# A change to a kernel

A Trainium2 kernel in raw Bass. Each change is traced through the code before it is run; then its result is given, and at the end why.

## The inputs

The reference program's inputs, by name, type and shape:

~~~text
x: float32 [8, 128, 128]
ctx_768: float32 [8, 128, 96]
mask_BxS_bf1: bool [8, 128]
mask_BxS2_bf1: bool [8, 128]
mask_BxS2_bk0: bool [8, 128]
L0_attn_Wq: float32 [128, 1024]
L0_attn_Wk: float32 [128, 1024]
L0_attn_Wv: float32 [128, 1024]
L0_attn_Wo: float32 [1024, 128]
L0_xattn_Wq: float32 [128, 512]
L0_xattn_Wk: float32 [96, 512]
L0_xattn_Wv: float32 [96, 512]
L0_xattn_Wout: float32 [512, 128]
L0_xattn_bout: float32 [128]
L0_ffn_router_w: float32 [8, 128]
L0_ffn_w1: float32 [8, 128, 512]
L0_ffn_b1: float32 [8, 512]
L0_ffn_w2: float32 [8, 512, 128]
L0_ffn_b2: float32 [8, 128]
L1_attn_Wq: float32 [16, 128, 64]
L1_attn_Wk: float32 [16, 128, 64]
L1_attn_Wv: float32 [16, 128, 64]
L1_attn_proj_w: float32 [128, 1024]
L1_attn_proj_b: float32 [128]
L1_xattn_Wq: float32 [128, 128]
L1_xattn_Wk: float32 [96, 128]
L1_xattn_Wv: float32 [96, 128]
L1_xattn_W_film_in: float32 [128, 256]
L1_xattn_b_film_in: float32 [256]
L1_xattn_W_film_out: float32 [128, 256]
L1_xattn_b_film_out: float32 [256]
L1_xattn_g_norm_in: float32 [128]
L1_xattn_b_norm_in: float32 [128]
L1_xattn_g_norm_out: float32 [128]
L1_xattn_b_norm_out: float32 [128]
L1_xattn_g_ffn: float32 [128]
L1_xattn_b_ffn: float32 [128]
L1_xattn_W1: float32 [128, 512]
L1_xattn_b1: float32 [512]
L1_xattn_W2: float32 [512, 128]
L1_xattn_b2: float32 [128]
L1_xattn_log_dt: float32 [128]
L1_xattn_A_re: float32 [128, 64]
L1_xattn_A_im: float32 [128, 64]
L1_xattn_C_re: float32 [128, 64]
L1_xattn_C_im: float32 [128, 64]
L1_xattn_D_skip: float32 [128]
L1_xattn_mod_gate: float32 []
L1_ffn_wqkv: float32 [2, 128, 1536]
L1_ffn_q_scale: float32 [2, 64]
L1_ffn_k_scale: float32 [2, 64]
L1_ffn_wo: float32 [2, 512, 128]
L1_ffn_ln_g: float32 [2, 128]
L1_ffn_ln_b: float32 [2, 128]
L1_ffn_w1: float32 [2, 128, 682]
L1_ffn_b1: float32 [2, 682]
L1_ffn_w2: float32 [2, 341, 128]
L1_ffn_b2: float32 [2, 128]
L2_attn_Wq: float32 [128, 128]
L2_attn_bq: float32 [128]
L2_attn_Wk: float32 [128, 128]
L2_attn_bk: float32 [128]
L2_attn_Wv: float32 [128, 128]
L2_attn_bv: float32 [128]
L2_attn_Wo: float32 [128, 128]
L2_attn_bo: float32 [128]
L2_attn_rel_k_emb: float32 [257, 8]
L2_attn_rel_v_emb: float32 [257, 8]
L2_xattn_Wq: float32 [128, 128]
L2_xattn_Wk: float32 [96, 128]
L2_xattn_Wv: float32 [96, 128]
L2_xattn_Wo: float32 [128, 128]
L2_ffn_gate_w: float32 [128, 8]
L2_ffn_w1: float32 [8, 128, 512]
L2_ffn_w2: float32 [8, 512, 128]
L3_attn_Wq_down: float32 [128, 1024]
L3_attn_Wk_down: float32 [128, 1024]
L3_attn_Wv_down: float32 [128, 1024]
L3_attn_Wq_up_c: float32 [64, 4]
L3_attn_Wq_up_e: float32 [64, 4]
L3_attn_Wk_up_c: float32 [64, 4]
L3_attn_Wk_up_e: float32 [64, 4]
L3_attn_Wv_up: float32 [64, 8]
L3_attn_Wc: float32 [128, 128]
L3_xattn_ln_x_g: float32 [96]
L3_xattn_ln_x_b: float32 [96]
L3_xattn_ln_l_g: float32 [128]
L3_xattn_ln_l_b: float32 [128]
L3_xattn_qn_g: float32 [64]
L3_xattn_kn_g: float32 [64]
L3_xattn_Wq: float32 [128, 128]
L3_xattn_Wkv: float32 [256, 96]
L3_xattn_Wlkv: float32 [256, 128]
L3_xattn_Wo: float32 [128, 128]
L3_xattn_bo: float32 [128]
L3_ffn_w_g: float32 [128, 8]
L3_ffn_c_fc: float32 [8, 128, 512]
L3_ffn_c_proj: float32 [8, 512, 128]
~~~

## The kernel

This version passes the check below. Parts that the changes do not touch are left out, as marked.

~~~python
import itertools
from contextlib import ExitStack
import numpy as np
import concourse.bass as bass
from concourse import mybir
LAYERS = (0, 1, 2, 3, 4, 5, 6, 7, 8, 9, 10, 11)
ALU = mybir.AluOpType
ACT = mybir.ActivationFunctionType
F32 = mybir.dt.float32
BF16 = mybir.dt.bfloat16
AX_X = mybir.AxisListType.X
ds = bass.ds
P = 128
B = 8
# ... lines 15 to 17 left out
BANK = 512
# ... lines 19 to 21 left out
    def __init__(self, sem, names, base=0):
        self.sem, self.names, self.now, self.base = sem, list(names), 0, base
# ... lines 24 to 42 left out
    def at(self, name, it=0):
        place = self.names.index(name)
        if isinstance(it, int) and it == self.last_turn:
            place -= sum(n in self.left_out for n in self.names[:place])
        return (it + 1) * len(self.names) + (self.base + place + 1)
# ... lines 48 to 59 left out
    def count(self, name):
        if name not in self.counts:
            self.counts[name] = Count(self.sem(name))
        self.counts[name].base = self.counts[name].raised
        return self.counts[name]
    def loop_marks(self, name, names, loops):
        count = self.count(name)
# ... lines 67 to 77 left out
        for _ in range(n):
# ... lines 79 to 81 left out
        for _ in range(n):
# ... lines 83 to 93 left out
        self.tensor, self.at = tensor, 0
# ... lines 95 to 106 left out
def layer_l0_xattn(core, tag, w):
    nc, ps, norm = core.nc, core.ps, NormInBlock(core, ready=2)
    next_norm = NormInBlock(core, earlier=norm)
    H, K = 8, 64
    CH = H * K // P
# ... lines 112 to 123 left out
    (ones_set, x_out, biased, filled, emptied, scores, tops, shifted, turned, exped, valued, inverse, normed, added) = (
        core.count(n) for n in (
            "ones_set", "x_out", "x_biased", "bank_filled", "bank_emptied", "attn_scores", "attn_tops", "attn_shifted",
            "attn_turned", "attn_exped", "attn_valued", "attn_inverse", "attn_normed", "attn_added"))
    TURNS = range(-1, B + 2)
    first = [("k", 0, 0), ("q", 0, 0), ("q", 0, 1)] + [("k", 0, i) for i in range(1, CH)]
# ... lines 130 to 306 left out
        self.sem, self.raised, self.base = sem, 0, 0
    def up(self, by=1):
        self.raised += by
        return by
    def at(self, n, by=1):
        return self.base + (n + 1) * by
class NormInBlock:
    EVENTS = ("stats", "aggr", "eps", "rstd", "xn", "turned")
    def __init__(self, core, src=None, out=None, earlier=None, ready=0):
        self.core, self.nc, self.ready = core, core.nc, ready
# ... lines 317 to 331 left out
        nc, core, half = self.nc, self.core, B // 2
# ... lines 333 to 342 left out
        core, half = self.core, B // 2
# ... lines 344 to 356 left out
        core, half = self.core, B // 2
# ... lines 358 to 369 left out
class SmallHeads:
# ... lines 371 to 373 left out
    def __init__(self, core, c, wo, more=None, o=None):
        self.core, self.nc, self.wo = core, core.nc, wo
# ... lines 376 to 436 left out
    def pe_back(self, pe, b, bank):
# ... lines 438 to 440 left out
        t.then_inc(self.back.sem, self.back.up())
# ... lines 442 to 482 left out
    def dve_norm(self, dve, b, bank):
        dve.wait_ge(self.back.sem, self.back.at(b))
# ... lines 485 to 530 left out
def layer_l2_xattn(core, tag, w):
    nc, ps, norm = core.nc, core.ps, NormInBlock(core, ready=1)
# ... lines 533 to 538 left out
        core.count(n) for n in ("ones_set", "keys_made", "values_made", "keys_out", "keys_read",
                                                "keys_out1", "values_out", "x_out", "queries_made", "queries_out"))
    keys_dve = core.count("moved")
    half = lambda h: slice(h * BANK, h * BANK + BANK)
    made = lambda bank: ps[bank][:, :].rearrange("p (b h d) -> p b h d", b=4, h=16)
    with nc.Block(tag, no_gpsimd_drain=True) as block:
# ... lines 545 to 594 left out
        def _(act):
# ... lines 596 to 607 left out
            for h in range(2):
                act.wait_ge(values_made.sem, values_made.at(h))
                nc.scalar.copy(sm.values_in(h), made(2 + h)).then_inc(values_out.sem, values_out.up())
# ... lines 611 to 632 left out
def layer_l3_attn(core, tag, w):
    nc, ps, norm = core.nc, core.ps, NormInBlock(core, ready=1)
    ahead = NormTwice(core, core.xn, earlier=norm)
    c = Carve(core.scratch)
    down = [w.take(8, P) for _ in range(3)]
# ... lines 638 to 643 left out
    (ones_set, eff_made, eff_out, x_out, made, rotated, k_summed, q_summed, keys_out, values_made, values_out) = (
        core.count(n) for n in ("ones_set", "eff_made", "eff_out", "x_out", "made", "rotated",
                                                "k_summed", "q_summed", "keys_out", "values_made", "values_out"))
# ... lines 647 to 651 left out
    with nc.Block(tag, no_gpsimd_drain=True) as block:
# ... lines 653 to 671 left out
        def _(pe):
            def effective(n):
                width = (32, 32, 16)[n]
# ... lines 675 to 678 left out
            def project(h, n):
                nc.tensor.matmul(ps[MADE_BANKS[h][n]][:, :], ORDER[n], core.xnT[:, half(h)], start=True, stop=True) \
                    .then_inc(made.sem, made.up())
# ... lines 682 to 761 left out
        def _(dve):
            norm.dve(dve)
            def rotate(h, n):
                name, table = (("k", cos), ("ks", sin), ("q", cos), ("qs", sin))[n]
                dve.wait_ge(made.sem, made.at(4 * h + n))
# ... lines 767 to 792 left out
class Route:
    BANK_OF_SCORES = 7
    def __init__(self, core, tag, c, w):
        self.core, self.nc, self.tag = core, core.nc, tag
# ... lines 797 to 799 left out
        self.picks, self.before = [c.take(B, 8) for _ in range(2)], [c.take(B, 8) for _ in range(2)]
# ... lines 801 to 803 left out
        at = 64 * n
# ... lines 805 to 807 left out
    def pe(self, pe):
        for b in range(B):
            mm = self.nc.tensor.matmul(self.scores()[:, b * 8:(b + 1) * 8], self.core.xnT[:, b * P:(b + 1) * P], self.wr,
                                       start=True, stop=True)
        mm.then_inc(self.scored.sem, self.scored.up())
# ... lines 813 to 837 left out
class RouteToPlaces(Route):
    CAP = int(2 * 1.25 * B * P // 8)
    CAP += CAP % 2
    FIRST, LAST = 2, 7
    TILES = -(-(LAST - FIRST) * CAP // P)
# ... lines 843 to 857 left out
        self.spots, self.row, self.given = c.take(2 * B, n), c.take(2 * B), c.take(2 * B)
        self.cleared, self.placed, self.sourced = (core.count(f"route_{n}") for n in ("cleared", "chosen", "gates"))
# ... lines 860 to 864 left out
    def pe_counts(self, pe, k):
# ... lines 866 to 868 left out
        mm = nc.tensor.matmul(counts, ones, self.before[k].rearrange("p b e -> p (b e)"), start=False, stop=(k == 0))
        if k == 1:
            mm = nc.tensor.matmul(self.by_batch(counts), ones, self.before[0][:, B - 1:B, :].broadcast_to([P, B, 8]),
                                  start=False, stop=True)
        mm.then_inc(self.counted.sem, self.counted.up())
# ... lines 874 to 919 left out
    def dve_given(self, dve):
# ... lines 921 to 924 left out
        nc.vector.tensor_reduce(self.given, self.spots, AX_X, ALU.add).then_inc(self.sourced.sem, self.sourced.up())
def expert_beside(buffer, width, e):
    at = width + 2 * BANK * e
    return buffer[:, at:at + BANK], buffer[:, at + BANK:at + 2 * BANK]
def mixture(core, tag, c, buffer, w1, w2, act_func, route, aside=None):
    nc, ps, x, norm = core.nc, core.ps, core.x, NormInBlock(core, ready=2)
    other = None if aside is None else NormInBlock(core, aside, aside, earlier=norm)
    ahead = NormInBlock(core, earlier=norm if other is None else other)
    E, HC = 8, 4
    UNITS, COUNTS_AT, ASIDE_AT = 2 * E, 2, 4
    UP_BANKS, Y_BANKS = (0, 1, 2, 3), (4, 5, 6)
    beside = [expert_beside(buffer, core.width[tag], e) for e in range(2)]
    wa, wb = [a for a, _ in beside], [b.rearrange("p (c d) -> p c d", c=HC) for _, b in beside]
    hT = [c.take(HC, BANK) for _ in range(2)]
    half = lambda h: slice(h * BANK, h * BANK + BANK)
    x_out, up_made, up_out, down_made, added = (core.count(n) for n in (
        "x_out", "expert_up", "expert_act", "expert_down", "expert_added"))
    loads = [core.count(f"expert_weights{s}") for s in range(2)]
    with nc.Block(tag, no_gpsimd_drain=True) as block:
        @block.sync
        def _(sp):
            for e in range(2, E):
                sp.wait_ge(down_made.sem, down_made.at(2 * (e - 2) + 1))
                load = loads[e % 2]
                sp.dma_start(wa[e % 2], w1[e]).then_inc(load.sem, load.up(16))
                sp.dma_start(wb[e % 2].rearrange("p c d -> p (c d)"), w2[e]).then_inc(load.sem, load.up(16))
# ... lines 951 to 960 left out
        def _(pe):
            def up(u):
                e, h = u // 2, u % 2
                if h == 0 and e < 2:
                    pe.wait_ge(core.expert_ahead[e], 32 * (EXPERTS_AHEAD.index(tag) + 1))
                elif h == 0:
                    pe.wait_ge(loads[e % 2].sem, loads[e % 2].at(e // 2 - 1, 32))
                for i in range(HC):
                    if u > 0:
                        pe.wait_ge(up_out.sem, up_out.at((u - 1) * HC + i))
                    nc.tensor.matmul(ps[UP_BANKS[i]][:, :], wa[e % 2][:, i * P:(i + 1) * P], core.xnT[:, half(h)],
                                     start=True, stop=True).then_inc(up_made.sem, up_made.up())
            def down(u):
                e, h = u // 2, u % 2
                pe.wait_ge(up_out.sem, up_out.at(u * HC + HC - 1))
                if u >= 3:
                    pe.wait_ge(added.sem, added.at(u - 3))
                for t in range(4):
                    for i in range(HC):
                        mm = nc.tensor.matmul(ps[Y_BANKS[u % 3]][:, t * P:(t + 1) * P], hT[h][:, i, t * P:(t + 1) * P],
                                              wb[e % 2][:, i, :], start=(i == 0), stop=(i == HC - 1))
                mm.then_inc(down_made.sem, down_made.up())
# ... lines 983 to 989 left out
            for u in range(1, UNITS + 1):
                if u < UNITS:
                    up(u)
                if u == COUNTS_AT:
                    route.pe_counts(pe)
                if u > 0:
                    down(u - 1)
            core.keep_clock(UP_BANKS[0], 1)
        @block.scalar
        def _(act):
            act.wait_ge(norm.turned.sem, norm.half(norm.turned, 0))
            nc.scalar.copy(core.xnT[:, half(0)], ps[Y_BANKS[0]][:, :]).then_inc(x_out.sem, x_out.up())
            core.load_table(act_func)
            for u in range(UNITS):
                if u == 1:
                    core.load_table(ACT.Exp)
                    route.act(act)
                    core.load_table(act_func)
                if u >= 2:
                    act.wait_ge(down_made.sem, down_made.at(u - 2))
                for i in range(HC):
                    act.wait_ge(up_made.sem, up_made.at(u * HC + i))
                    nc.scalar.activation(hT[u % 2][:, i, :], ps[UP_BANKS[i]][:, :], act_func) \
                        .then_inc(up_out.sem, up_out.up())
        @block.vector
        def _(dve):
# ... lines 1016 to 1018 left out
            nc.vector.tensor_copy(core.xnT[:, half(1)], ps[Y_BANKS[1]][:, :]).then_inc(x_out.sem, x_out.up())
            route.dve(dve)
            dve.wait_ge(route.done.sem, route.done.at(0))
            for u in range(UNITS):
                if u == ASIDE_AT and other is not None:
                    other.dve(dve)
                dve.wait_ge(down_made.sem, down_made.at(u))
                if u >= 2:
                    dve.wait_ge(added.sem, added.at(u - 2))
                for t in range(4):
                    b = u % 2 * 4 + t
                    v = nc.vector.scalar_tensor_tensor(
                        out=x[:, b, :], in0=ps[Y_BANKS[u % 3]][:, t * P:(t + 1) * P],
                        scalar=route.gates[:, u // 2, b:b + 1], in1=x[:, b, :], op0=ALU.mult, op1=ALU.add)
# ... lines 1033 to 1036 left out
def pe_logits(core, pe, tag, wr, done):
    pe.wait_ge(*core.w_loaded[tag])
    for b in range(B):
        mm = core.nc.tensor.matmul(core.ps[0][:, b * 8:(b + 1) * 8], core.xnT[:, b * P:(b + 1) * P], wr,
                                   start=True, stop=True)
    mm.then_inc(done.sem, done.up())
# ... lines 1043 to 1070 left out
def layer_l3_ffn(core, tag, w, w1, w2):
    nc, ps, x, norm = core.nc, core.ps, core.x, NormInBlock(core, out=core.rows[:, :, 0:D], ready=2)
    E, HC = 8, 4
    c = Carve(core.scratch)
    route = RouteToPlaces(core, tag, c, w)
    CAP, FIRST, LAST, TILES = route.CAP, route.FIRST, route.LAST, route.TILES
    dense = lambda experts: [(e, h) for e in experts for h in range(2)]
    jobs = dense(range(FIRST)) + [(LAST, 0)] + [(e, None) for e in range(FIRST, LAST)] + [(LAST, 1)]
    A, Z = 2 * FIRST + 1, 2 * FIRST + 1 + LAST - FIRST
    UP_BANKS, Y_BANKS = (0, 1, 2, 3), (4, 5, 6)
    TURN_BANKS = (7, Y_BANKS[A % 3], 7, 7)
    HALF = P // 2
    wa_rest, wb_rest = c.take(E - 2, HC * P), c.take(E - 2, HC, D)
    beside = [expert_beside(w.tensor, core.width[tag], e) for e in range(2)]
    wa = [a for a, _ in beside] + [wa_rest[:, e, :] for e in range(E - 2)]
    wb = [b.rearrange("p (c d) -> p c d", c=HC) for _, b in beside] + [wb_rest[:, e] for e in range(E - 2)]
    hT = [c.take(HC, BANK) for _ in range(2)]
    taken, takenT = c.take(TILES, D + 1), c.take(TILES * P)
    made, back, sent = c.take(TILES, D), c.take(2 * B, D), c.take(TILES)
    assert c.at <= SCRATCH - B * (D + 1)
    half = lambda h: slice(h * BANK, h * BANK + BANK)
    flat = lambda ap: ap.rearrange("p a b -> p (a b)")
    groups = [slice(g, min(g + 4, TILES)) for g in range(0, TILES, 4)]
    x_out, up_made, up_out, down_made, added, filled, emptied = (core.count(n) for n in (
        "x_out", "expert_up", "expert_act", "expert_down", "expert_added", "bank_filled", "bank_emptied"))
    load, summed = core.count("experts_loaded"), core.count("rows_summed")
# ... lines 1097 to 1103 stand in the diff
        t = s * CAP // P
        if s % 2:
            return [(0, HALF, t, HALF), (HALF, P, t + 1, 0), (HALF + P, P, t + 2, 0)]
        return [(0, P, t, 0), (P, P, t + 1, 0), (2 * P, HALF, t + 2, 0)]
    with nc.Block(tag, no_gpsimd_drain=True) as block:
        @block.sync
        def _(sp):
            for first, last in ((2, 5), (5, 8)):
                to, rest = slice(first - 2, last - 2), slice(first, last)
# ... lines 1113 to 1115 left out
            for n, count in enumerate((4, 4, 8)):
                sp.wait_ge(put[n].sem, put[n].at(0, 16 * count))
            for g, tiles in enumerate(groups):
                sp.dma_start(taken[:, tiles, :], core.taken_dram[tiles.start * P:tiles.stop * P, :]
                             .rearrange("(t p) d -> p t d", p=P)).then_inc(fetched[g].sem, fetched[g].up(16))
            sp.wait_ge(stored.sem, stored.at(0, 16 * TILES))
            for h in range(2):
                for k in range(2):
                    first = 1 + (B * k + 4 * h) * P
                    sp.dma_start(back[:, B * k + 4 * h:B * k + 4 * h + 4, :],
                                 core.made_dram[first:first + 4 * P, :].rearrange("(t p) d -> p t d", p=P)) \
                        .then_inc(returned[2 * h + k].sem, returned[2 * h + k].up(16))
            for h in range(2):
                four = slice(4 * h, 4 * h + 4)
                sp.wait_ge(summed.sem, summed.at(2 * h + 1))
                sp.dma_start(core.out[:, four, :], x[:, four, :]).then_inc(core.stored, 16)
        @block.gpsimd
        def _(pool):
            route.pool(pool)
# ... lines 1135 to 1137 left out
            nc.gpsimd.tensor_scalar(core.rows[:, :, D], route.tokens, 1.0, None, ALU.mult).then_inc(named.sem, named.up())
# ... lines 1139 to 1142 left out
            for k in range(2):
                pool.wait_ge(route.placed.sem, route.placed.at(k))
# ... lines 1145 to 1147 left out
                        pool.wait_ge(named_again.sem, named_again.at(b // 4))
                    to = put[2 if k else b // 4]
                    nc.gpsimd.indirect_dma_start(core.taken_dram, bass.IndirectOffsetOnAxis(core.places[:, n:n + 1], 0),
                                                 core.rows[:, b, :], None).then_inc(to.sem, to.up(16))
            pool.wait_ge(to_send.sem, to_send.at(0))
# ... lines 1153 to 1159 stand in the diff
        def _(pe):
            def up(j, chunks=range(HC)):
                e, h = jobs[j]
                if e < 2:
                    pe.wait_ge(core.expert_ahead[e], 32 * (EXPERTS_AHEAD.index(tag) + 1))
                else:
                    pe.wait_ge(load.sem, load.at(0, 64))
                tokens = takenT[:, (e - FIRST) * CAP:(e - FIRST) * CAP + CAP] if h is None else core.xnT[:, half(h)]
                for i in chunks:
                    if j > 0:
                        pe.wait_ge(up_out.sem, up_out.at((j - 1) * HC + i))
                    nc.tensor.matmul(ps[UP_BANKS[i]][:, 0:N(j)], wa[e][:, i * P:(i + 1) * P], tokens,
                                     start=True, stop=True).then_inc(up_made.sem, up_made.up())
            def down(j):
                e, h = jobs[j]
                pe.wait_ge(up_out.sem, up_out.at(j * HC + HC - 1))
                if j >= 3:
                    pe.wait_ge(added.sem, added.at(j - 3))
                for n, (t, width, _, part) in enumerate([(P * t, P, 0, 0) for t in range(4)] if h is not None else pieces(j)):
                    for i in range(HC):
# ... lines 1180 to 1185 stand in the diff
                if g == 0:
                    pe.wait_ge(route.done.sem, route.done.at(0))
                elif g == 1:
                    pe.wait_ge(added.sem, added.at(A - 3))
                else:
# ... lines 1191 to 1194 left out
            norm.pe(pe, 0, Y_BANKS[0])
            pe.wait_ge(x_out.sem, x_out.at(0))
            up(0, range(2))
            norm.pe(pe, 1, Y_BANKS[1])
# ... lines 1199 to 1201 left out
            route.pe(pe)
            for j in range(1, A):
                up(j)
                if j < 3:
                    route.pe_counts(pe, j - 1)
                down(j - 1)
            down(A - 1)
            turn(0)
            turn(1)
# ... lines 1211 to 1221 stand in the diff
            act.wait_ge(norm.turned.sem, norm.half(norm.turned, 0))
            nc.scalar.copy(core.xnT[:, half(0)], ps[Y_BANKS[0]][:, :]).then_inc(x_out.sem, x_out.up())
            core.load_table(ACT.Gelu)
            def empty(g):
                act.wait_ge(filled.sem, filled.at(g))
# ... lines 1227 to 1229 left out
            for j in range(len(jobs)):
                if j == 1:
                    core.load_table(ACT.Exp)
                    route.act(act)
                    core.load_table(ACT.Gelu)
                if j == A:
                    empty(0)
                    empty(1)
                if j in (A + 1, A + 2):
                    empty(1 + j - A)
                if j >= 2:
                    act.wait_ge(down_made.sem, down_made.at(j - 2))
                for i in range(HC):
# ... lines 1243 to 1254 stand in the diff
                    half_at, full_at = (0, P) if (j - A) % 2 else (2 * P, 0)
                    nc.vector.tensor_copy(flat(made[:, full_tile:full_tile + 2, :]), bank[:, full_at:full_at + 2 * P])
                    v = nc.vector.tensor_copy(made[part:part + HALF, half_tile, :],
                                              bank[part:part + HALF, half_at:half_at + P])
                else:
                    if j >= 2:
                        dve.wait_ge(added.sem, added.at(j - 2 if j < A else 3))
                    for t in range(4):
                        b = 4 * h + t
                        v = nc.vector.scalar_tensor_tensor(
# ... lines 1265 to 1279 stand in the diff
                nc.vector.tensor_scalar(column, column, float(B * P), None, ALU.add) \
                    .then_inc(named_again.sem, named_again.up())
            norm.dve(dve)
            dve.wait_ge(norm.turned.sem, norm.half(norm.turned, 1))
            dve.wait_ge(x_out.sem, x_out.at(0))
            nc.vector.tensor_copy(core.xnT[:, half(1)], ps[Y_BANKS[1]][:, :]).then_inc(x_out.sem, x_out.up())
            route.dve(dve)
            dve.wait_ge(route.done.sem, route.done.at(0))
# ... lines 1288 to 1290 left out
            for j in range(1, A):
                add(j)
            route.dve_given(dve)
            for g in range(4):
                dve.wait_ge(fetched[g].sem, fetched[g].at(0, 16))
            route.link(nc.vector.scalar_tensor_tensor(out=sent, in0=taken[:, :, D], scalar=0.5, in1=route.idle,
                                                      op0=ALU.is_lt, op1=ALU.mult))
            route.link(nc.vector.tensor_tensor(sent, sent, taken[:, :, D], ALU.add))
            nc.vector.tensor_copy(core.sources[:, :], sent).then_inc(to_send.sem, to_send.up())
            for j in range(A, len(jobs)):
                add(j)
# ... lines 1302 to 1309 stand in the diff
    CAP = int(P * 2.0 / E) + 1
    N = B * CAP
    PARTS = ((0, 3), (3, 6), (6, 8))
    c = Carve(core.scratch)
    wr, b1, b2, tri, order = w.take(E), w.take(E, HC), w.take(E), w.take(P), w.take(CAP)
    placed, scored = w.take(B, E, CAP), w.take(B, E, CAP)
    given = [w.take(B, P)[0:CAP * (last - first)] for first, last in PARTS]
    wa, wb = c.take(E, HC * P), c.take(E, HC, D)
    taken, yT = c.take(E, B, CAP), c.take(B, E, CAP)
    hT = [c.take(HC, N) for _ in range(2)]
# ... lines 1320 to 1322 left out
    UP_BANKS, DOWN_BANKS, TURN_BANK, OUT_BANKS = (0, 1, 2), (3, 4), 5, (6, 7)
    half = lambda h: slice(h * BANK, h * BANK + BANK)
    flat = lambda ap: ap.rearrange("p a b -> p (a b)")
    (chain, logits_done, shifted, exp_done, ready, turned, chosen, back, masked, counted, x_out, found,
     weighed, gathered, copied, up, gelu, down, down_out, filled, emptied, spread, added) = (
        core.count(n) for n in (
            "route_chain", "route_logits", "route_shifted", "route_exp", "route_by_token", "route_by_expert",
            "route_chosen", "route_gates", "route_picks", "route_counts", "x_out", "attn_tops",
            "attn_shifted", "attn_scores", "qk_out", "attn_projected", "attn_exped", "attn_valued", "attn_outs",
            "bank_filled", "bank_emptied", "attn_turned", "attn_added"))
    weights_loaded = [core.count(f"expert_weights{n}") for n in range(2)]
    turns = [("given", k, h) for k in range(3) for h in range(2)] + [("out", k, h) for k in range(3) for h in range(2)]
    at = {1: {0: turns[0], 1: turns[1]}, 2: {0: turns[2], 1: turns[3]}, 3: {0: turns[4], 1: turns[5]},
          5: {0: turns[6], 1: turns[7]}, 7: {0: turns[8], 1: turns[9]}, 9: {0: turns[10], 1: turns[11]}}
    spread_at = {6: 0, 8: 1, 10: 2}
    with nc.Block(tag, no_gpsimd_drain=True) as block:
        @block.sync
        def _(sp):
            for n in range(2):
                four, load = slice(4 * n, 4 * n + 4), weights_loaded[n]
                sp.dma_start(wa[:, four, :], w1[four].rearrange("e p f -> p e f")).then_inc(load.sem, load.up(16))
                sp.dma_start(wb[:, four].rearrange("p e c d -> p e (c d)"), w2[four].rearrange("e p f -> p e f")) \
                    .then_inc(load.sem, load.up(16))
        @block.gpsimd
        def _(pool):
            for h in range(2):
                norm.pool(pool, h)
            pool.wait_ge(weighed.sem, weighed.at(3))
            conv_kernels(core, pool, 2)
        @block.tensor
        def _(pe):
# ... lines 1354 to 1367 left out
            nc.tensor.transpose(ps[1][0:64, 0:P], flat(prob), core.ident[:, :]).then_inc(turned.sem, turned.up())
            core.keep_clock(2, 2)
            pe.wait_ge(chosen.sem, chosen.at(0))
            nc.tensor.transpose(ps[2][:, 0:64], left, core.ident[0:64, 0:64]).then_inc(back.sem, back.up())
            pe.wait_ge(masked.sem, masked.at(0))
            nc.tensor.matmul(ps[3][:, 0:64], tri, flat(mask), start=True, stop=True).then_inc(counted.sem, counted.up())
# ... lines 1374 to 1383 left out
            def turn(task):
# ... lines 1385 to 1388 left out
                first, last = PARTS[k]
                if kind == "given":
                    pe.wait_ge(weighed.sem, weighed.at(2 * h + 1))
                else:
                    pe.wait_ge(down_out.sem, down_out.at(last - 1))
# ... lines 1394 to 1398 left out
            for e in range(E + 3):
# ... lines 1400 to 1420 left out
                if 1 <= e <= E:
# ... lines 1422 to 1427 left out
                    m.then_inc(down.sem, down.up())
# ... lines 1429 to 1431 left out
        def _(act):
# ... lines 1433 to 1442 left out
            for e in range(E):
                if e >= 2:
                    act.wait_ge(down.sem, down.at(e - 2))
# ... lines 1446 to 1451 left out
        def _(dve):
# ... lines 1453 to 1467 left out
            dve.wait_ge(back.sem, back.at(0))
            nc.vector.tensor_copy(flat(mask), ps[2][:, 0:64]).then_inc(masked.sem, masked.up())
# ... lines 1470 to 1477 left out
            for n in range(B // 2):
                dve.wait_ge(found.sem, found.at(n))
                nc.vector.tensor_tensor(spots[1][:, by_two(n), :], spots[0][:, by_two(n), :], spread_out(prob, n),
                                        ALU.mult).then_inc(weighed.sem, weighed.up())
# ... lines 1482 to 1492 left out
            for e in range(E + 2):
                if e in at:
                    empty(at[e][0])
                if 1 <= e <= E:
                    dve.wait_ge(down.sem, down.at(e - 1))
# ... lines 1498 to 1506 left out
def layer_l0_attn(core, tag, w):
    nc, ps, norm = core.nc, core.ps, NormInBlock(core)
    ahead = NormInBlock(core, earlier=norm)
    CH, K = 8, 64
    c = Carve(core.scratch)
    wqT, wo, wk, wvT = w.take(CH, P), w.take(CH, D), w.take(CH * P), w.take(CH, P)
    both = c.take(2 * CH, D)
    ek, ekT, us, gg, mm = c.take(CH, P), c.take(CH * P), c.take(CH * P), c.take(CH, D), c.take(D)
# ... lines 1515 to 1520 left out
     sums_act, heads_made, inverse, scaled, joined, joined_out, projected, added) = (
        core.count(n) for n in (
            "x_out", "keys_out1", "keys_out", "keys_made", "attn_tops", "attn_exped", "attn_turned", "qk_out",
            "exped_left", "queries_made", "queries_out", "attn_shifted", "attn_scores", "attn_inverse", "attn_normed",
            "attn_valued", "attn_outs", "attn_projected", "attn_added"))
    with nc.Block(tag, no_gpsimd_drain=True) as block:
# ... lines 1527 to 1603 left out
        def _(act):
# ... lines 1605 to 1620 left out
            for s in range(B + 1):
# ... lines 1622 to 1629 left out
                if 0 <= s - 1 < B:
                    act.wait_ge(joined.sem, joined.at(s - 1))
                    nc.scalar.copy(mm, ps[G_BANKS[0]][:, 0:D]).then_inc(joined_out.sem, joined_out.up())
# ... lines 1633 to 1677 left out
def layer_l1_attn(core, tag, w):
    nc, ps, norm = core.nc, core.ps, NormInBlock(core)
# ... lines 1680 to 1697 left out
     copied, valued, outs, added) = (
        core.count(n) for n in (
            "x_out", "bank_filled", "bank_emptied", "attn_back", "v_stored", "v_loaded0", "v_loaded1",
            "attn_scores", "attn_tops", "attn_exped", "attn_inverse", "attn_normed", "attn_turned",
            "attn_shifted", "attn_valued", "attn_outs", "attn_added"))
# ... lines 1703 to 1717 left out
    for count, names in ((emptied, [n for n in order if not by_dve(n)]), (emptied_dve, [n for n in order if by_dve(n)])):
        emptied_by.update((name, (count.sem, count.at(n))) for n, name in enumerate(names))
    def placed(u, m, src):
        dst, first, scale = (qT, 4 * (m - 4), K ** -0.5) if m < 8 else (kT, 4 * (m - 8), 1.0)
        return (dst[:, u % 2, :, :].rearrange("p s (t i) -> p s t i", i=H)[:, :, :, first:first + 4],
                src[:, :].rearrange("p (i s t) -> p s t i", i=4, t=8), scale)
    with nc.Block(tag, no_gpsimd_drain=True) as block:
# ... lines 1725 to 1739 left out
        def _(pool):
            for h in range(2):
                norm.pool(pool, h)
            for n in TURNS:
                if 0 <= n + 1 < STEPS:
                    for i in range(2):
                        part = prob[:, (n + 1) % 2, 4 * i:4 * i + 4, :]
# ... lines 1747 to 1758 left out
        def _(pe):
# ... lines 1760 to 1765 left out
            def project(u, m):
# ... lines 1767 to 1771 left out
                else:
                    weight, first = (wq, 4 * (m - 4)) if m < 8 else (wk, 4 * (m - 8))
# ... lines 1774 to 1783 left out
            for n in TURNS:
# ... lines 1785 to 1808 left out
                if 0 <= n + 2 < STEPS:
                    u, first = (n + 2) // 4, (n + 2) % 4 * 4
# ... lines 1811 to 1897 left out
        def _(dve):
# ... lines 1899 to 1903 left out
            for n in TURNS:
# ... lines 1905 to 1922 left out
                for u, m in projections(n):
                    if by_dve(("in", u, m)):
# ... lines 1925 to 1932 left out
                        else:
                            out, src, scale = placed(u, m, src)
# ... lines 1935 to 1944 left out
    def __init__(self, core, out, earlier=None, ready=0):
        super().__init__(core, out=out, earlier=earlier, ready=ready)
        self.first, self.chained = core.count("norm_first"), core.count("chained")
    def pool(self, pool, h):
        core, tt, rows = self.core, self.nc.gpsimd.tensor_tensor, slice(B // 2 * h, B // 2 * (h + 1))
# ... lines 1950 to 1961 left out
def layer_l3_xattn(core, tag, w):
    nc, ps = core.nc, core.ps
# ... lines 1964 to 1983 left out
    flat = lambda ap: ap.rearrange("p a b -> p (a b)")
# ... lines 1985 to 1989 left out
     inverse, divided, turned_out, outT, projected, added) = (
        core.count(n) for n in (
            "ones_set", "qk_turned", "keys_out1", "keys_made", "values_made", "values_out", "squared", "reduced",
            "summed", "rooted", "united", "turned_half", "keys_out", "x_out", "x_biased", "qk_made", "made_squared",
            "made_reduced", "made_clamped", "made_rooted", "added_half", "keys_read", "queries_out", "queries_made",
            "qk_out", "attn_scores", "attn_tops", "attn_shifted", "attn_turned", "attn_exped", "attn_valued",
            "attn_inverse", "attn_normed", "attn_turned_out", "attn_outT", "attn_projected", "attn_added"))
    TURNS = range(-2, STEPS + 1)
    with nc.Block(tag, no_gpsimd_drain=True) as block:
# ... lines 1999 to 2018 left out
        def _(pe):
# ... lines 2020 to 2033 left out
            def make(s):
# ... lines 2035 to 2043 left out
                t.then_inc(made.sem, made.up())
# ... lines 2045 to 2120 left out
        def _(act):
# ... lines 2122 to 2142 left out
            for s in TURNS:
# ... lines 2144 to 2150 left out
                if 0 <= s + 2 < STEPS:
                    act.wait_ge(made.sem, made.at(s + 2))
# ... lines 2153 to 2157 left out
                if s == -1:
                    for n in range(2):
                        act.wait_ge(keys_turned.sem, keys_turned.at(n))
                        nc.scalar.activation(kT[:, in_half(n), 0:P], ps[n][:, :].rearrange("p (b t) -> p b t", b=4),
                                             ACT.Copy, scale=gk).then_inc(keys_out.sem, keys_out.up())
                if 0 <= s - 1 < STEPS:
                    act.wait_ge(turned_out.sem, turned_out.at(s - 1))
                    nc.scalar.copy(flat(oT), ps[7][:, 0:2 * P]).then_inc(outT.sem, outT.up())
                if 0 <= s < STEPS:
                    for h in range(H):
                        act.wait_ge(turned.sem, turned.at(2 * s + h))
                        nc.scalar.activation(prob[:, h, :, :], ps[2 + h][:, :].rearrange("p (n t) -> p n t", n=4), ACT.Exp,
                                             scale=K ** -0.5) \
# ... lines 2171 to 2242 left out
    nc, ps, norm = core.nc, core.ps, NormInBlock(core, ready=2)
# ... lines 2244 to 2255 left out
    after = sm.shift.rearrange("p n k -> p (n k)")
# ... lines 2257 to 2272 left out
        core.count(n) for n in ("ones_set", "x_out", "queries_made", "keys_made", "values_made",
                                "queries_out", "keys_read", "keys_out", "values_out", "rel_made", "rel_out_act",
                                "rel_out_dve", "x_biased", "relv_made", "relv_turned", "relv_normed"))
# ... lines 2276 to 2490 left out
def layer_l1_ffn(core, tag, w):
# ... lines 2492 to 2494 left out
    CHUNKS = len(WIDTHS)
# ... lines 2496 to 2498 left out
    GATED_BANKS, DOWN_BANK = (((0, 1), (2, 3), (0, 1)), ((2, 3), (6, 7), (2, 3))), (5, 1)
# ... lines 2500 to 2508 left out
    gl, hT = c.take(2, BANK), [c.take(CHUNKS, BANK) for _ in range(2)]
# ... lines 2510 to 2523 left out
    flat = lambda ap: ap.rearrange("p b d -> p (b d)")
# ... lines 2525 to 2537 left out
    with nc.Block(tag, no_gpsimd_drain=True) as block:
        @block.gpsimd
        def _(pool):
# ... lines 2541 to 2569 left out
            def add_bias(d, h):
                pool.wait_ge(xn_made.sem, xn_made.at(2 * (8 * d + 4 * h + 3) + 1))
                part = res[:, in_half(h), :]
                nc.gpsimd.tensor_tensor(part, part, b2[d].unsqueeze(1).broadcast_to([P, B // 2, D]), ALU.add) \
                    .then_inc(biased.sem, biased.up())
                if d == DEPTH - 1:
                    pool.wait_ge(biased.sem, biased.at(DEPTH + 2 * h))
                    xs = core.x[:, in_half(h), :]
                    nc.gpsimd.tensor_tensor(xs, xs, part, ALU.add).then_inc(biased.sem, biased.up())
            for d in range(DEPTH):
                for s in range(-2, B):
# ... lines 2581 to 2585 left out
                    if s + 2 < B:
                        pool.wait_ge(summed.sem, summed.at(g + 2))
# ... lines 2588 to 2595 left out
        def _(pe):
# ... lines 2597 to 2692 left out
            def up(d, h, i):
                n, m = chunk_at(d, h, i), WIDTHS[i]
                if n >= 2:
                    pe.wait_ge(gated.sem, gated.at(n - 2))
                pe.wait_ge(taken.sem, taken.at(hand_at(d, (5, 8)[h])))
                for part in range(2):
                    mm = nc.tensor.matmul(ps[GATED_BANKS[h][i][part]][0:m, :],
                                          w1[d][:, part * HID + i * P:part * HID + i * P + m], xn2T[:, half(h)],
                                          start=True, stop=True)
                mm.then_inc(up_made.sem, up_made.up())
            def down(d, h):
                pe.wait_ge(gated.sem, gated.at(chunk_at(d, h, CHUNKS - 1)))
                for t in range(4):
                    for i, m in enumerate(WIDTHS):
                        mm = nc.tensor.matmul(ps[DOWN_BANK[h]][:, t * P:(t + 1) * P], hT[h][0:m, i, t * P:(t + 1) * P],
                                              w2[d][0:m, i, :], start=(i == 0), stop=(i == CHUNKS - 1))
                mm.then_inc(down_made.sem, down_made.up())
# ... lines 2710 to 2713 left out
            for d in range(DEPTH):
# ... lines 2715 to 2751 left out
                last = 8 * d + 7
# ... lines 2753 to 2765 left out
        def _(act):
# ... lines 2767 to 2790 left out
            def scale(g):
# ... lines 2792 to 2811 left out
            for d in range(DEPTH):
# ... lines 2813 to 2848 left out
                last = 8 * d + 7
# ... lines 2850 to 2863 left out
        def _(dve):
# ... lines 2865 to 2934 left out
            for d in range(DEPTH):
# ... lines 2936 to 2975 left out
                last = 8 * d + 7
# ... lines 2977 to 3027 left out
def conv_kernels(core, pool, part):
    nc, s = core.nc, core.ssm
    N, R, S = SSM, TAPS, SEGMENTS
# ... lines 3031 to 3094 left out
def top_attention(core, tag, c, spare, toe, wq, wk, wv, film, film_bias, gate, g_in, b_in, u, scale_out, shift_out):
# ... lines 3096 to 3120 left out
    LAST = B - 1
    TURNS = range(-1, B + 2)
    FILM_BANKS = (4, 5, 6)
    with nc.Block(tag, no_gpsimd_drain=True) as block:
# ... lines 3125 to 3134 left out
        def _(pool):
# ... lines 3136 to 3147 left out
            for h in range(2):
                norm.wait_xn(pool, B // 2 * h + B // 2 - 1)
                part = u[:, in_half(h), :]
# ... lines 3151 to 3247 left out
        def _(act):
# ... lines 3249 to 3264 left out
            def take_film(b, n):
                bank = ps[FILM_BANKS[b % 3]]
                scale, shift = ((film_in[:, 0, :], film_in[:, 1, :]), (scale_out[:, b, :], shift_out[:, b, :]))[n]
# ... lines 3268 to 3329 left out
        def _(dve):
# ... lines 3331 to 3355 left out
            step, last = Link(dve, last_steps), e_left[LAST % 2]
# ... lines 3357 to 3370 left out
def state_space_out(core, tag, c, toe, u, scale_out, shift_out, w1, w2, b1, b2, gf, bf, g_out, b_out):
    nc, ps = core.nc, core.ps
    GROUPS, HC = D // 16, 4
# ... lines 3374 to 3759 left out
~~~

## The check

Each version is built for the chip and then run in the instruction-level simulator with its race detector on. The run must end, and the outputs must be finite and agree with the reference within bounds. A version can fail by a data race, a semaphore race, a deadlock, NaN or inf, wrong values, a read of memory that it has not written, or a refusal by the build. The simulator fills memory that was never written with NaN and refuses most reads of bytes that still belong to an earlier tile. The race detector takes semaphore waits and drains, with what follows from them, as order. Queue order serves between TensorE's matmuls and transposes, except in the row-tile case below; on another engine it does not order a compute instruction's write after an earlier compute instruction's read, whatever the distance. It also counts as data races, when nothing orders them, two engines on one PSUM bank and 32-partition quadrant, reads included; two matmuls from different row tiles of one tiling mode into one bank and quadrant; and two Pool instructions in which different Q7 cores both read or both write the same 16 partitions, the cores being counted from each operand's start partition. A wait on an engine's compute instruction covers its earlier compute instructions. Most reads of SBUF or PSUM bytes last written under another tensor's name are refused, padding included.

## Change 1, to the kernel above

~~~diff
--- before.py
+++ after.py
@@ -1097,7 +1097,8 @@
     put, stored = [core.count(f"rows_put{n}") for n in range(3)], core.count("rows_stored")
     fetched = [core.count(f"rows_fetched{g}") for g in range(4)]
     returned = [core.count(f"rows_returned{n}") for n in range(4)]
-    named, named_again, to_send = (core.count(n) for n in ("rows_named", "rows_named_again", "rows_to_send"))
+    named, named_again, to_send, part_made, part_out, weighed = (core.count(n) for n in (
+        "rows_named", "rows_named_again", "rows_to_send", "part_made", "part_out", "rows_weighed"))
     N = lambda j: BANK if jobs[j][1] is not None else CAP
     def pieces(j):
         s = j - A
@@ -1153,7 +1154,10 @@
             for t in range(TILES):
                 last = min((t * P + P - 1) // CAP, LAST - FIRST - 1)
                 n = min(P, (LAST - FIRST) * CAP - t * P)
-                pool.wait_ge(added.sem, added.at(A + last))
+                if last == LAST - FIRST - 1:
+                    pool.wait_ge(part_out.sem, part_out.at(t - pieces(Z - 1)[0][2]))
+                else:
+                    pool.wait_ge(added.sem, added.at(A + last))
                 nc.gpsimd.indirect_dma_start(core.made_dram, bass.IndirectOffsetOnAxis(core.sources[0:n, t:t + 1], 0),
                                              made[0:n, t, :], None).then_inc(stored.sem, stored.up(16))
         @block.tensor
@@ -1180,6 +1184,8 @@
                         mm = nc.tensor.matmul(ps[Y_BANKS[j % 3]][part:part + width, n * P:(n + 1) * P],
                                               hT[j % 2][:, i, t:t + width], wb[e][:, i, :],
                                               start=(i == 0), stop=(i == HC - 1))
+                    if j == Z - 1 and n < 2:
+                        mm.then_inc(part_made.sem, part_made.up())
                 mm.then_inc(down_made.sem, down_made.up())
             def turn(g):
                 pe.wait_ge(fetched[g].sem, fetched[g].at(0, 16))
@@ -1211,11 +1217,13 @@
             for j in range(A, len(jobs) + 1):
                 if j < Z:
                     pe.wait_ge(emptied.sem, emptied.at(((j - A + 1) * CAP - 1) // (4 * P)))
+                if j == Z:
+                    down(j - 1)
                 if j < len(jobs):
                     up(j)
                 if j in (A, A + 1):
                     turn(2 + j - A)
-                if j > A:
+                if j > A and j != Z:
                     down(j - 1)
         @block.scalar
         def _(act):
@@ -1243,12 +1251,27 @@
                     act.wait_ge(up_made.sem, up_made.at(j * HC + i))
                     nc.scalar.activation(hT[j % 2][:, i, 0:N(j)], ps[UP_BANKS[i]][:, 0:N(j)], ACT.Gelu) \
                         .then_inc(up_out.sem, up_out.up())
+            act.wait_ge(route.sourced.sem, route.sourced.at(0))
+            for h in range(2):
+                act.wait_ge(returned[2 * h + 1].sem, returned[2 * h + 1].at(0, 16))
+                for n in range(B + 4 * h, B + 4 * h + 4):
+                    nc.scalar.activation(back[:, n, :], back[:, n, :], ACT.Copy, scale=route.given[:, n:n + 1]) \
+                        .then_inc(weighed.sem, weighed.up())
         @block.vector
         def _(dve):
             def add(j):
                 e, h = jobs[j]
+                bank = ps[Y_BANKS[j % 3]]
+                if j == Z - 1:
+                    for n, (_, width, tile, _) in enumerate(pieces(j)):
+                        if n < 2:
+                            dve.wait_ge(part_made.sem, part_made.at(n))
+                        else:
+                            dve.wait_ge(down_made.sem, down_made.at(j))
+                        nc.vector.tensor_copy(made[0:width, tile, :], bank[0:width, n * P:(n + 1) * P]) \
+                            .then_inc(part_out.sem, part_out.up())
+                    return
                 dve.wait_ge(down_made.sem, down_made.at(j))
-                bank = ps[Y_BANKS[j % 3]]
                 if h is None:
                     _, _, half_tile, part = pieces(j)[0 if (j - A) % 2 else 2]
                     full_tile = pieces(j)[1][2] - (0 if (j - A) % 2 else 1)
@@ -1265,15 +1288,16 @@
                             out=x[:, b, :], in0=bank[:, t * P:(t + 1) * P], scalar=route.gates[:, e, b:b + 1],
                             in1=x[:, b, :], op0=ALU.mult, op1=ALU.add)
                 v.then_inc(added.sem, added.up())
-            def take_back(h, k):
-                dve.wait_ge(returned[2 * h + k].sem, returned[2 * h + k].at(0, 16))
-                if k == 1:
-                    dve.wait_ge(summed.sem, summed.at(2 * h))
+            def take_back(h):
+                half_of = lambda ap, first: flat(ap[:, first + 4 * h:first + 4 * h + 4, :])
+                dve.wait_ge(returned[2 * h].sem, returned[2 * h].at(0, 16))
                 for b in range(4 * h, 4 * h + 4):
-                    n = B * k + b
-                    v = nc.vector.scalar_tensor_tensor(out=x[:, b, :], in0=back[:, n, :], scalar=route.given[:, n:n + 1],
+                    v = nc.vector.scalar_tensor_tensor(out=x[:, b, :], in0=back[:, b, :], scalar=route.given[:, b:b + 1],
                                                        in1=x[:, b, :], op0=ALU.mult, op1=ALU.add)
                 v.then_inc(summed.sem, summed.up())
+                dve.wait_ge(summed.sem, summed.at(2 * h))
+                dve.wait_ge(weighed.sem, weighed.at(4 * h + 3))
+                nc.vector.tensor_tensor(half_of(x, 0), half_of(x, 0), half_of(back, B), ALU.add)                     .then_inc(summed.sem, summed.up())
             def name_again(h):
                 dve.wait_ge(put[h].sem, put[h].at(0, 64))
                 column = core.rows[:, 4 * h:4 * h + 4, D]
@@ -1302,8 +1326,7 @@
             dve.wait_ge(route.sourced.sem, route.sourced.at(0))
             dve.wait_ge(added.sem, added.at(Z))
             for h in range(2):
-                for k in range(2):
-                    take_back(h, k)
+                take_back(h)
 def layer_l0_ffn(core, tag, w, w1, w2):
     nc, ps, norm = core.nc, core.ps, NormInBlock(core, ready=2)
     E, HC = 8, 4
~~~

### Trace

1. Hunks in order.
 - Hunk 1 adds three counts: `part_made`, `part_out` and `weighed` (under the name "rows_weighed").
 - Hunk 2: Pool's scatter from `made` waits on `part_out` for the tiles of the last gathered expert, and on `added` for the rest.
 - Hunk 3: PE's `down(Z - 1)` raises `part_made` after each of pieces 0 and 1. Bank touched: `Y_BANKS[j % 3]`.
 - Hunk 4: in PE's tail loop, `down(Z - 1)` moves ahead of `up(Z)`.
 - Hunk 5: ACT scales `back[:, 8:16, :]` in place by `route.given` and raises `weighed`. In DVE's `add`, a branch for `j == Z - 1` copies piece by piece, raises `part_out` and returns.
 - Hunk 6: `take_back(h)` takes the first choice with its gate, then adds the scaled second choice in one `tensor_tensor`.
 - Hunk 7: the final loop calls `take_back(h)` once per half.

2. Constants.
 - `CAP = int(2 * 1.25 * 8 * 128 // 8)` = 320, which is even. FIRST = 2 and LAST = 7. TILES = ceil(1600 / 128) = 13.
 - Jobs 0 to 3 are experts 0 and 1 dense, job 4 is (7, 0), jobs 5 to 9 are experts 2 to 6, and job 10 is (7, 1). So A = 5, Z = 10 and `len(jobs)` = 11.
 - `pieces(9)`: s = 4 and t = 10, giving (0, 128, 10, 0), (128, 128, 11, 0), (256, 64, 12, 0).

3. Hunk 2, are the indices right?
 - t = 0: (127) // 320 = 0, wait `added.at(5)`. t = 9: 1279 // 320 = 3, wait `added.at(8)`, which is job 8.
 - t = 10, 11, 12 give last = 4, so the waits are `part_out.at(0)`, `at(1)`, `at(2)`. Tile 12 sends n = min(128, 1600 - 1536) = 64 rows.
 - DVE writes `made[0:width, tile, :]` with widths 128, 128, 64 on tiles 10, 11, 12 and raises `part_out` once each. Row counts and semaphore values match.

4. Hunk 4, can the moved `down(9)` block PE?
 - Trip j = 9 runs `up(9)`, then `down(8)`. Trip j = 10 runs `down(9)`, then `up(10)`. Trip j = 11 runs `down(10)`.
 - `down(9)` waits `up_out.at(39)`, made by ACT in job 9, which needs `up(9)` and `down_made.at(7)`; both are issued earlier. It also waits `added.at(6)`, job 6, the previous user of its bank.
 - ACT's job 10 needs `down_made.at(8)` and `up(10)`. `down(10)` waits `added.at(7)`. No cycle arises among these.

5. Hunk 3 with the DVE branch of hunk 5, with banks in hand. Job 9 uses `Y_BANKS[9 % 3]` = `Y_BANKS[0]` = bank 4.
 - PE per piece: `ps[Y_BANKS[j % 3]][part:part + width, n * P:(n + 1) * P]`. Piece 0 writes bank 4, partitions 0 to 127, columns 0 to 127, in four matmuls, and the fourth carries `part_made.up()`. Piece 1 writes bank 4, partitions 0 to 127, columns 128 to 255. Piece 2 writes partitions 0 to 63, columns 256 to 383.
 - DVE: `dve.wait_ge(part_made.sem, part_made.at(0))`, then `tensor_copy(made[0:128, 10, :], bank[0:128, 0:128])`, a read of bank 4 on all four quadrants.

6. Does anything hold piece 1's matmuls back until that copy is done?
 - Inside the piece loop of `down` the printed waits stand before the loop: `up_out` and `added.at(j - 3)`. Neither depends on `part_out`, which is waited on only by Pool.
 - So PE goes straight from piece 0 to piece 1, while piece 0's completion releases the copy. Both touch bank 4, quadrants 0 to 3, with no order between them.
 - The columns are disjoint, but the Trainium skill's page on PSUM says a TensorE write with a VectorE read on one bank and quadrant collides even at disjoint columns, and that the hardware does not arbitrate. The check counts the same pair as a race.
 - The second copy, released by `part_made.at(1)`, stands likewise beside piece 2 in quadrants 0 and 1.
 - Before the change the copy waited for `down_made.at(9)`, after the last matmul. That order is gone for n = 0 and 1. This is a fault on every schedule.

7. The branch returns before `v.then_inc(added.sem, added.up())`. Who still expects job 9 in `added`?
 - With one increment per job, jobs 0 to 8 raise nine, and job 10 the tenth. The end of DVE has `dve.wait_ge(added.sem, added.at(Z))`, that is base + 11.
 - The printed lines show no other increment of `added`, and the old indexing `added.at(A + last)` fits one per job. The wait stands one short, so DVE would stop there, `summed` would stay unraised, and SP's output stores would not go out.
 - This is a second fault, later in time: DVE reaches it after job 10.

8. Hunk 5, ACT operands.
 - `back[:, 8:16, :]` comes from loads k = 1, `returned[2 * h + 1]`, full at 16, and ACT waits for that.
 - `route.given` is written by `dve_given`, which raises `sourced`, and ACT waits for it. The scale is a [128, 1] SBUF pointer, which the Trainium skill's ScalarE page allows. No unwritten bytes are read.

9. Hunk 6.
 - h = 0 raises `summed` to base + 1, waits for that, waits `weighed.at(3)`, then adds and raises base + 2. h = 1 goes to base + 3 and base + 4, with `weighed.at(7)`.
 - SP waits `summed.at(1)` and `summed.at(3)`, which match. ACT's eight increments meet both `weighed` waits. The waits also order DVE's re-read of x.

10. Two faults remain. The bank 4 pair of step 6 arises during job 9, before the missing `added` increment of step 7 can stop DVE after job 10. The race detector should therefore meet PE's piece 1 write beside DVE's piece 0 read first. A hang is the forecast's rival if races are only reported after a finished run.

Verdict before the run: it fails with a data race (chance of passing: 2 in 100).

### Result

The version failed with a data race.

~~~text
PsumBankConflict: PSUM bank conflict (core 0): DVE READ(bank) and the earlier PE WRITE(bank) both use PSUM bank 4, partitions 0-31, and nothing orders them: the earlier instruction is PE instruction #5153 and engine DVE is only synchronized with PE instructions through #5149.
Prior Instruction I-13817 :  PE Matmult out=[dt.float32@bank_set+2176:[[4096, 128], [1, 128]]] in=[dt.float32@scratch_set+7488:[[25088, 128], [1, 128]], dt.float32@scratch_set+11840:[[25088, 128], [1, 128]]] start_tensor_calc=False stop_tensor_calc=True tile_size=(128, 128) tile_position=(0, 0)  update:S[part_made]++1
Current Instruction I-14148 : DVE TensorCopy wait:S[part_made]>=1 out=[dt.float32@scratch_set+16845:[[25088, 128], [1, 128]]] in=[dt.float32@bank_set+2048:[[4096, 128], [1, 128]]]  update:S[part_out]++1
~~~

## Trying a fix

Step 6 found this fault: the DVE copy, I-14148, reads PSUM bank 4 after `part_made` reaches 1, synchronized with PE only through #5149, while #5153 (I-13817, at +2176) belongs to piece 1. Step 7's missing `added` increment is mended too.

~~~diff
--- before.py
+++ after.py
@@ -1181,6 +1181,9 @@
                     pe.wait_ge(added.sem, added.at(j - 3))
                 for n, (t, width, _, part) in enumerate([(P * t, P, 0, 0) for t in range(4)] if h is not None else pieces(j)):
+                    bank = ps[TURN_BANKS[3] if j == Z - 1 and n == 1 else Y_BANKS[j % 3]]
+                    if j == Z - 1 and n == 2:
+                        pe.wait_ge(part_out.sem, part_out.at(0))
                     for i in range(HC):
-                        mm = nc.tensor.matmul(ps[Y_BANKS[j % 3]][part:part + width, n * P:(n + 1) * P],
+                        mm = nc.tensor.matmul(bank[part:part + width, n * P:(n + 1) * P],
                                               hT[j % 2][:, i, t:t + width], wb[e][:, i, :],
                                               start=(i == 0), stop=(i == HC - 1))
@@ -1269,5 +1272,6 @@
                         else:
                             dve.wait_ge(down_made.sem, down_made.at(j))
-                        nc.vector.tensor_copy(made[0:width, tile, :], bank[0:width, n * P:(n + 1) * P]) \
+                        src = ps[TURN_BANKS[3]] if n == 1 else bank
+                        nc.vector.tensor_copy(made[0:width, tile, :], src[0:width, n * P:(n + 1) * P]) \
                             .then_inc(part_out.sem, part_out.up())
                     return
@@ -1325,5 +1329,5 @@
                 add(j)
             dve.wait_ge(route.sourced.sem, route.sourced.at(0))
-            dve.wait_ge(added.sem, added.at(Z))
+            dve.wait_ge(added.sem, added.at(Z - 1))
             for h in range(2):
                 take_back(h)
~~~

Piece 1 moves to bank 7, which PE's wait for `emptied.at(3)` in trip 9 shows free. Piece 2 returns to bank 4 only after `part_out.at(0)`, so each copy stands beside writes to another bank. That copy needs only piece 0, so the new wait closes no cycle. Ten `added` increments now meet `added.at(Z - 1)`. The remaining risk is a left-out use of bank 7 or a fault in the unreached ACT and `take_back` lines. Chance of passing: 85 in 100.

The patched version passed the check.

The passing run confirms both mends together; neither was run alone, nor the patched version on a chip. The patch cures the pair in the message by changing banks; its new wait gives up the overlap of the first copy with piece 2 and with the PE work queued behind piece 2. "needs only piece 0" is false: DVE reaches that copy after `add(8)`, whose `down(8)` PE has already issued, so still no cycle. Bank 7's emptying and `add(0)` rest partly on left-out lines.

## Why change 1 failed

The rule, in the check and on the Trainium skill's page on PSUM, is that two engines conflict on one bank and 32-partition quadrant, even where their columns are disjoint, when nothing keeps their accesses apart in time. Before the change the copy waited for `down_made`, raised after the last piece.

A chip could be harmed too: that page reports `PSUM_COLLISION` and wrong reads where such accesses overlap in time. Not run there.

The trace in hindsight. The forecast was right. Step 6 decided it, on the bank and slices set out in step 5, and the message names a matmul of piece 1 beside the copy of piece 0.

Step 7's second fault, ten increments of `added` against a wait for eleven, was not reached by the failing run, so its hang was not seen. The patched version waits for ten, with `added.at(Z - 1)`. Step 10's doubt, whether a hang might be reported first, is settled by the result.

To carry over. When a PSUM result is released piece by piece so that another engine can copy early, check which bank the next piece is written to: disjoint columns of one bank and quadrant still collide, unless a wait holds the next write back until the copy is done. Check also that an early return keeps the increment that a later wait counts, or that the wait's count is lowered to match.
